# A change to a kernel

A Trainium2 kernel in raw Bass. Each change is traced through the code before it is run; then its result is given, and at the end why.

## The inputs

The reference program's inputs, by name, type and shape:

~~~text
L0_attn_x: float32 [8, 512, 128]
L0_attn_W_in: float32 [4, 128, 776]
L0_attn_conv_w: float32 [4, 512, 4]
L0_attn_conv_b: float32 [4, 512]
L0_attn_dt_bias: float32 [4, 8]
L0_attn_A_log: float32 [4, 8]
L0_attn_D: float32 [4, 8]
L0_attn_gate_norm_w: float32 [4, 256]
L0_attn_W_out: float32 [4, 256, 128]
L0_attn_block_norm_w: float32 [4, 128]
L0_attn_final_norm_w: float32 [128]
L0_ffn_norm_weight: float32 [128]
L0_ffn_router_w: float32 [8, 128]
L0_ffn_sw1: float32 [128, 512]
L0_ffn_sb1: float32 [512]
L0_ffn_sw2: float32 [512, 128]
L0_ffn_sb2: float32 [128]
L0_ffn_ew1: float32 [8, 128, 512]
L0_ffn_eb1: float32 [8, 512]
L0_ffn_ew2: float32 [8, 512, 128]
L0_ffn_eb2: float32 [8, 128]
L0_c: float32 [8, 128]
L0_wmod: float32 [128, 768]
~~~

## The kernel

This version passes the check below. Parts that the changes do not touch are left out, as marked.

~~~python
import concourse.bass as bass
from concourse import mybir
from contextlib import ExitStack
F32 = mybir.dt.float32
BF16 = mybir.dt.bfloat16
F32R = mybir.dt.float32r
ACT = mybir.ActivationFunctionType
ALU = mybir.AluOpType
AX = mybir.AxisListType
P = 128
NB, L, DM = 8, 512, 128
NL, DI, NH, HD, DS = 4, 256, 8, 32, 128
CH = 128
NC = L // CH
NE, HE = 8, 512
STEPS = NL * NB
EXPLN = "natural_log_exp_and_others"
C_WDT, C_BNW, C_CW, C_CB, C_DTB, C_NA, C_D, C_GW = 0, 32, 33, 49, 53, 54, 55, 57
NPAR = 60
NX = NE + 1
HT = HE // P
F_B1, F_B2, F_NW, F_FW, F_RW = 0, NX * HT, NX * HT + NX, NX * HT + NX + 1, NX * HT + NX + 2
NPAR2 = F_RW + NE
K_ID, K_MASK, K_SEL, K_SELX = 0, 128, 640, 1664
K_SELD, K_M1, K_M2, K_EPS5, K_EPS8, K_TRI = 1920, 1952, 1953, 1954, 1955, 1956
NCST = K_TRI + 64
W_COL = [DI, DI + P, 2 * DI, 2 * DI + DS, 0, P]
X0, X1, TB, TC = 0, 1, 2, 3
SILU_TURN = [3, 4, 0, 5]
TURN_BANK = [4, 6, 7, 4]
def wait(eng, sem, value):
    if isinstance(value, int) and value <= 0:
        return
    eng.wait_ge(sem, value)
def build(nc, x, w_in, w_out, par, cst, c_t, wmod, par2, w1, w2, out):
    ctx = ExitStack()
    with ctx:
        scope = [ctx]
        def sb(name, cols, dt=F32, parts=P):
            return scope[0].enter_context(nc.sbuf_tensor(name, [parts, cols], dt))
        def sem(name):
            return ctx.enter_context(nc.semaphore(name))
        bank = [ctx.enter_context(nc.psum_tensor(f"bank{i}", [P, 512], F32)) for i in range(8)]
        h = sb("h", NB * L)
        xT = sb("xT", NB * L)
        PAR = sb("PAR", NL * NPAR)
        CST = sb("CST", NCST)
        MOD = sb("MOD", 48)
        ident = CST[:, K_ID:K_ID + P]
        eps5, eps8 = CST[:, K_EPS5:K_EPS5 + 1], CST[:, K_EPS8:K_EPS8 + 1]
        mean128 = sb("mean128", P)
        mean256 = sb("mean256", P)
        idb, onesb = sb("idb", P, BF16), sb("onesb", P, BF16)
        maskb = sb("maskb", 512, BF16)
        selb = sb("selb", 1024, BF16)
        selxb = sb("selxb", 256, BF16)
        ones_row = sb("ones_row", P)
        PAR2 = sb("PAR2", NPAR2)
        RAW = [sb(f"RAW{w}", NX * HE) for w in range(2)]
        scope[0] = ExitStack()
        xin = sb("xin", NB * L)
        bst, mv, rstd, lnv = sb("bst", 32 * 6), sb("mv", 64), sb("rstd", 32), sb("lnv", 32)
        cT, cS, wm = sb("cT", NB), sb("cS", NB), sb("wm", 6 * DM)
        gsg = sb("gsg", 16)
        scope[0].close()
        scope[0] = ctx
# ... lines 67 to 72 left out
        CT = sb("CT", L, BF16, parts=32)
# ... lines 74 to 78 left out
        nselb = sb("nselb", 1024, BF16)
        WA = [sb(f"WA{t}", P) for t in range(6)]
        WDT = sb("WDT", 32)
        WO_raw = sb("WO_raw", 2 * DM)
        sqh, lnm, rB, hn = sb("sqh", L), sb("lnm", L), sb("rB", L), sb("hn", L)
        cv = [sb(f"cv{t}", L) for t in range(4)]
        xbc = [sb(f"xbc{t}", L) for t in range(4)]
        zraw = [sb(f"zraw{t}", L) for t in range(2)]
        u, ax, ex, ln1 = sb("u", P), sb("ax", P), sb("ex", P), sb("ln1", P)
        dt_, dA, cum, r1, r2 = sb("dt_", P), sb("dA", P), sb("cum", P), sb("r1", P), sb("r2", P)
        p0, p1, p2 = sb("p0", P, BF16), sb("p1", P, BF16), sb("p2", P, BF16)
        ecs, wdec, spend = sb("ecs", P), sb("wdec", P), sb("spend", 32, BF16)
        P4 = sb("P4", L, BF16, parts=32)
        DTW, dec = sb("DTW", 2 * P + 32), sb("dec", 32)
        xtok = [sb(f"xtok{c}", 384) for c in range(NC)]
        dtx = [sb(f"dtx{c}", DI) for c in range(NC)]
        xw = [sb(f"xw{c}", DI) for c in range(NC - 1)]
        E = [sb(f"E{g}", 512) for g in range(2)]
        M = [sb(f"M{i}", 512) for i in range(4)]
        S = [None] + [sb(f"S{c}", DI) for c in range(1, NC)]
        E2 = [sb(f"E2_{t}", 384) for t in range(2)]
        zs = sb("zs", 2 * 2 * L)
        yt = [sb(f"yt{t}", L) for t in range(2)]
        ti = [sb(f"ti{t}", 384) for t in range(2)]
        WO = sb("WO", 2 * DM)
# ... lines 104 to 109 left out
        WH = [sb(f"WH{w}", NX * HE, F32R) for w in range(2)]
        WL = [sb(f"WL{w}", NX * HE, F32R) for w in range(2)]
# ... lines 112 to 115 left out
        def prep_bank(n):
            return bank[0 if isinstance(n, int) and n == 0 else 7]
        s_x = [sem(f"x{q}_in") for q in range(4)]
        s_cst, s_par, s_mod = sem("cst_in"), sem("par_in"), sem("mod_in")
        const_v, const_p = sem("const_v"), sem("const_p")
        bn_v, rstd_a, xn_v, xt_mm, xt_ev = sem("bn_v"), sem("rstd_a"), sem("xn_v"), sem("xt_mm"), sem("xt_ev")
        xr_mm = sem("xr_mm")
        cs_a, mod_mm, mod_v = sem("cs_a"), sem("mod_mm"), sem("mod_v")
        wa = [sem(f"wa{t}") for t in range(6)]
        zc_a, dec_a = sem("zc_a"), sem("dec_a")
        tap_v = [sem(f"tap{t}_v") for t in range(4)]
        s_wo, p4_in = sem("wo_in"), sem("p4_in")
        wdt_a, hup, sqh_a, ms_mm, rb_a, hn_v = sem("wdt_a"), sem("hup"), sem("sqh_a"), sem("ms_mm"), sem("rb_a"), sem("hn_v")
        dt_mm, pj_mm, silu_a, dtc_v, dta_a, tr_mm = sem("dt_mm"), sem("pj_mm"), sem("silu_a"), sem("dtc_v"), sem("dta_a"), sem("tr_mm")
        g_mm, t_mm, t_ev, d_mm, e_a, m_v, y_mm = sem("g_mm"), sem("t_mm"), sem("t_ev"), sem("d_mm"), sem("e_a"), sem("m_v"), sem("y_mm")
        px_p, st_mm, s_v, e2_mm, e2_a, yi_mm = sem("px_p"), sem("st_mm"), sem("s_v"), sem("e2_mm"), sem("e2_a"), sem("yi_mm")
        fin_v, fin_p, wos_a = sem("fin_v"), sem("fin_p"), sem("wos_a")
        sq_a, ss_mm, ry_a, out_mm, o_v = sem("sq_a"), sem("ss_mm"), sem("ry_a"), sem("out_mm"), sem("o_v")
        s_ffw, s_out = sem("ffw_in"), sem("out_done")
        wh_a, wl_v, wl_p, c3_v = sem("wh_a"), sem("wl_v"), sem("wl_p"), sem("c3_v")
        pa, pv, pm_mm = sem("prep_a"), sem("prep_v"), sem("prep_mm")
        u_mm, r_a, hi_v, lo_v, dn_mm = sem("u_mm"), sem("r_a"), sem("hi_v"), sem("lo_v"), sem("dn_mm")
        bc_mm, b2_v = sem("bc_mm"), sem("b2_v")
        cb_mm, eo_a, ec_v, acc_p, fo_v, ft_mm, ob_a = [sem(n) for n in ("cb_mm", "eo_a", "ec_v", "acc_p", "fo_v", "ft_mm", "ob_a")]
        def steps(eng, body):
            body(0, A=True, B=False, C=False, N=True)
            body(1, A=True, B=True, C=False, N=True)
            body(2, A=True, B=True, C=True, N=True)
            with eng.Fori(3, STEPS - 1) as k:
                body(k, A=True, B=True, C=True, N=True)
            body(STEPS - 1, A=True, B=True, C=True, N=False)
            body(STEPS, A=False, B=True, C=True, N=False)
            body(STEPS + 1, A=False, B=False, C=True, N=False)
        def blocks(eng, body):
            body(0, prep=True)
            body(1, prep=True)
            with eng.Fori(2, NB - 1) as b:
                body(b, prep=True)
            body(NB - 1, prep=False)
        block = ctx.enter_context(nc.Block())
        @block.sync
        def _(sp):
            def rows(src, at, n):
                return src[bass.ds(at, P * n)].rearrange("(p n) -> p n", n=n)
            def load_input(q):
                sp.dma_start(xin[:, q * 1024:(q + 1) * 1024].rearrange("p (n d) -> p n d", d=DM),
                             x[q * 1024:(q + 1) * 1024, :].rearrange("(n p) d -> p n d", p=P)).then_inc(s_x[q], 16)
            load_input(0)
            sp.dma_start(CST[:, :], cst).then_inc(s_cst, 16)
            sp.dma_start(cT[:, :], c_t).then_inc(s_mod, 16)
            sp.dma_start(wm[:, :], wmod).then_inc(s_mod, 16)
            for q in range(1, 4):
                load_input(q)
            sp.dma_start(PAR[:, :], par).then_inc(s_par, 16)
            for t in range(6):
                sp.dma_start(WA[t][:, :], rows(w_in, t * P * P, P)).then_inc(wa[t], 16)
            sp.dma_start(PAR2[:, :], par2).then_inc(s_ffw, 16)
            for w, src in enumerate((w1, w2)):
                sp.dma_start(RAW[w][:, :], src).then_inc(s_ffw, 16)
            def body(k, A, B, C, N):
                if B:
                    j = k - 1
                    at_j = sp.snap(j // NB * (2 * DM * P))
                    wait(sp, wos_a, 2 * j)
                    sp.dma_start(WO_raw[:, :], rows(w_out, at_j, 2 * DM)).then_inc(s_wo, 16)
                if N:
                    at = [sp.snap((k + 1) // NB * (6 * P * P) + t * P * P) for t in range(6)]
                for t in range(6):
                    if N:
                        wait(sp, pj_mm, 6 * k + t + 1)
                        sp.dma_start(WA[t][:, :], rows(w_in, at[t], P)).then_inc(wa[t], 16)
                if A:
                    if B:
                        wait(sp, d_mm, 8 * k)
                    wait(sp, dtc_v, 11 * k + 9)
                    for c in range(NC):
                        sp.dma_start(P4[:, c * CH:(c + 1) * CH], p2[32 * c:32 * c + 32, :]).then_inc(p4_in, 16)
            steps(sp, body)
            sp.wait_ge(s_ffw, 48)
            def store(b):
                first_row = sp.snap(b * L)
                sp.wait_ge(ob_a, b + 1)
                sp.dma_start(out[bass.ds(first_row, L), :].rearrange("(s p) d -> p s d", p=P),
                             ob.rearrange("p (s d) -> p s d", s=4)).then_inc(s_out, 16)
            store(0)
            with sp.Fori(1, NB) as b:
                store(b)
            sp.wait_ge(s_out, 16 * NB)
        @block.tensor
        def _(pe):
# ... lines 206 to 208 left out
            for i in range(6):
                ins = mm(bank[4][:, 8 * i:8 * i + 8], wm[:, i * DM:(i + 1) * DM], cS[:, :], start=True, stop=True)
            ins.then_inc(mod_mm, 1)
            pe.wait_ge(s_cst, 16)
            for q in range(4):
                pe.wait_ge(s_x[q], 16)
                for odd in range(2):
                    wait(pe, xt_ev, 2 * q + odd - 1)
                    for n in range(4):
                        at = ((2 * q + odd) * 4 + n) * P
                        ins = nc.tensor.transpose(bank[2 * odd + 1][:, n * P:(n + 1) * P], xin[:, at:at + P], ident)
                    ins.then_inc(xr_mm, 1)
            def turn_input(b, odd):
                wait(pe, xn_v, b + 1)
                wait(pe, hup, b - 1)
                for n in range(4):
                    ins = nc.tensor.transpose(bank[2 + 4 * odd][:, n * P:(n + 1) * P], xn[odd][:, n * P:(n + 1) * P], ident)
                ins.then_inc(xt_mm, 1)
            for b in range(4):
                turn_input(b, b % 2)
            pe.wait_ge(const_v, 2)
            pe.wait_ge(sqh_a, 1)
            mm(bank[0][:, :], mean128[:, :], sqh[:, :], start=True, stop=True).then_inc(ms_mm, 1)
# ... lines 232 to 234 left out
            def square_mean(n):
                wait(pe, pa, 11 * n + 1)
                wait(pe, pv, 25 * n)
                mm(prep_bank(n)[:, :], mean128[:, :], sqf[:, :], start=True, stop=True).then_inc(pm_mm, 1)
            def mean(n):
                wait(pe, pv, 25 * n + 2)
                wait(pe, pa, 11 * n + 2)
                wait(pe, ob_a, n - 1)
                mm(prep_bank(n)[:, :], mean128[:, :], xT[:, bass.ds(n * L, L)], start=True, stop=True).then_inc(pm_mm, 1)
            def variance(n):
                wait(pe, pa, 11 * n + 4)
                mm(prep_bank(n)[:, :], mean128[:, :], sqf[:, :], start=True, stop=True).then_inc(pm_mm, 1)
            def square_mean_2(n):
                wait(pe, pa, 11 * n + 7)
                mm(prep_bank(n)[:, :], mean128[:, :], sqf[:, :], start=True, stop=True).then_inc(pm_mm, 1)
            def logits(n):
                wait(pe, pv, 25 * n + 6)
                for c in range(4):
                    ins = mm(prep_bank(n)[:, 8 * c:8 * c + 8], nT[:, c * P:(c + 1) * P], PAR2[:, F_RW:F_RW + NE],
                             start=True, stop=True)
                ins.then_inc(pm_mm, 1)
            NEXT = {9: square_mean, 15: mean, 19: variance, 25: square_mean_2, 31: logits}
            prepare = list(NEXT.values())
            def body(k, A, B, C, N):
                j, i2 = k - 1, k - 2
                if B and not A:
# ... lines 261 to 264 left out
                    for e in range(NX):
                        ins = mm(bank[1][:, e:e + 1], RAW[1][:, e * HE + (HT - 1) * P:(e + 1) * HE],
                                 PAR2[:, F_B1 + HT * e + HT - 1:F_B1 + HT * e + HT], start=True, stop=True)
                    ins.then_inc(bc_mm, 1)
                if A:
                    wait(pe, hn_v, k + 1)
                    wait(pe, wdt_a, k + 1)
                    wait(pe, s_v, 5 * j - 2)
                    for c in range(NC):
                        ins = mm(bank[4][32 * c:32 * c + 32, 0:CH], WDT[:, :], hn[:, c * CH:(c + 1) * CH],
                                 start=True, stop=True, tile_position=(0, 32 * c))
                    ins.then_inc(dt_mm, 1)
                def project(t):
                    wait(pe, wa[t], 16 * (k + 1))
                    wait(pe, tap_v[t - 2], 4 * (k + 1))
                    mm(bank[t % 2][:, :], WA[t][:, :], hn[:, :], start=True, stop=True).then_inc(pj_mm, 1)
                def square_mean():
                    wait(pe, sq_a, 2 * (i2 + 1))
                    if B:
                        wait(pe, t_ev, 4 * j + 2)
                    else:
                        wait(pe, fin_v, 4 * (i2 + 1))
                    mm(bank[6][:, :], mean256[:, :], sqy[0][:, :], start=True, stop=False)
                    mm(bank[6][:, :], mean256[:, :], sqy[1][:, :], start=False, stop=True).then_inc(ss_mm, 1)
                def project_out():
                    wait(pe, wos_a, 2 * (i2 + 1))
                    if B:
                        wait(pe, t_ev, 4 * j + 3)
                    mm(bank[7][:, :], WO[:, 0:DM], y2[0][:, :], start=True, stop=False)
                    mm(bank[7][:, :], WO[:, DM:2 * DM], y2[1][:, :], start=False, stop=True).then_inc(out_mm, 1)
                def turn(c):
                    if c == 0:
                        if A:
                            wait(pe, dtc_v, 11 * k + 1)
                        else:
                            wait(pe, s_v, 5 * j - 2)
                    elif c == 1:
                        wait(pe, fin_v, 4 * j - 3)
                    elif c == 2:
                        wait(pe, fin_v, 4 * j - 2)
                    else:
                        wait(pe, t_ev, 4 * j + 1)
                    for n, t in enumerate((X0, X1, TB)):
                        ins = nc.tensor.transpose(bank[TURN_BANK[c]][:, n * P:(n + 1) * P],
                                                  xbc[t][:, c * CH:(c + 1) * CH], ident)
                    ins.then_inc(t_mm, 1)
                def decays(c):
                    for g in range(2):
                        i = 2 * c + g
                        if i >= 2:
                            wait(pe, e_a, 8 * j + i - 1)
                        else:
                            if i == 0:
                                wait(pe, p4_in, 64 * (j + 1))
                            wait(pe, fin_v, 4 * j - 1 + g)
                        dst = bank[2 + g]
                        pc = P4[:, c * CH:(c + 1) * CH]
                        mm(dst[:, :], idb[:, :], maskb[:, :], start=True, stop=False)
                        mm(dst[:, :], pc, nselb[0:32, g * 512:(g + 1) * 512], start=False, stop=False)
                        for n in range(4):
                            hh = 4 * g + n
                            ins = mm(dst[:, n * P:(n + 1) * P], selb[0:32, hh * P:(hh + 1) * P], pc,
                                     start=False, stop=(n == 3))
                        ins.then_inc(d_mm, 1)
                def within(c):
                    wait(pe, m_v, 8 * j + 2 * c + 2)
                    wait(pe, px_p, 7 * j + 2 * c + 1)
                    if c == 0 and C:
                        wait(pe, ry_a, 2 * i2 + 1)
                        wait(pe, o_v, i2 + 1)
                    elif c == 0:
                        wait(pe, t_ev, 4 * j + 3)
                    for hh in range(NH):
                        q = 32 * (hh % 4)
                        ins = mm(bank[6 + hh // 4][q:q + 32, c * CH:(c + 1) * CH], dtx[c][:, hh * HD:(hh + 1) * HD],
                                 M[2 * (c % 2) + hh // 4][:, (hh % 4) * CH:(hh % 4 + 1) * CH], start=True, stop=True,
                                 tile_position=(0, q))
                    ins.then_inc(y_mm, 1)
                if B:
                    decays(0)
                    wait(pe, silu_a, 6 * j + 6)
                    wait(pe, s_v, 5 * j)
                    for c in range(NC):
                        cs = slice(c * CH, (c + 1) * CH)
                        ins = mm(bank[5][:, cs], xbc[TB][:, cs], xbc[TC][:, cs], start=True, stop=True)
                    ins.then_inc(g_mm, 1)
                    for c in range(3):
                        turn(c)
# ... lines 353 to 358 left out
                def rows_of_heads(t):
                    if t == 0:
                        wait(pe, t_ev, 4 * j + 4)
                    else:
                        wait(pe, e2_a, 2 * j + 1)
                    mm(bank[4][:, 128:512], selxb[0:32, t * P:(t + 1) * P], P4[:, 128:512],
                       start=True, stop=True).then_inc(e2_mm, 1)
                if C and not B:
                    wait(pe, b2_v, 2)
                    wait(pe, pa, 11)
                    wait(pe, fin_v, 4 * STEPS)
                    network(0, 0, prep=True)
                if C:
# ... lines 372 to 408 left out
                if B:
# ... lines 410 to 413 left out
                    mm(bank[4][:, DI:2 * DI], xtok[1][:, 256:384], xw[1][:, :], start=True, stop=True).then_inc(st_mm, 1)
                    wait(pe, m_v, 8 * j + 8)
                    wait(pe, px_p, 7 * j + 6)
                    mm(bank[5][:, 0:DI], xtok[2][:, 256:384], xw[2][:, :], start=True, stop=True).then_inc(st_mm, 1)
# ... lines 418 to 424 left out
                if B:
                    wait(pe, s_v, 5 * j + 5)
                    for t in range(2):
                        wait(pe, e_a, 8 * j + 7 + t)
                        for c in range(1, NC):
                            cs = slice(c * CH, (c + 1) * CH)
# ... lines 431 to 434 left out
            def project_early(n, t):
                wait(pe, wa[t], 16 * (n + 1))
                wait(pe, hn_v, n + 1)
                mm(bank[t][:, :], WA[t][:, :], hn[:, :], start=True, stop=True).then_inc(pj_mm, 1)
# ... lines 439 to 444 left out
            def turn_weights(n):
                wait(pe, pv, 25 * n + 24)
                for c in range(4):
                    ins = nc.tensor.transpose(bank[7][:, :].bitcast(BF16)[0:32, c * P:(c + 1) * P],
                                              C3[:, 32 * c:32 * c + 32], idb[:, :])
                ins.then_inc(pm_mm, 1)
            OWN = {5: turn_weights}
# ... lines 452 to 492 left out
            def body_ff(b, prep):
                for e in range(1 if isinstance(b, int) and b == 0 else 0, NX):
                    network(b, e, prep)
# ... lines 496 to 510 left out
            def turn_out(b):
                wait(pe, fo_v, b + 1)
                for c in range(4):
                    ins = nc.tensor.transpose(bank[7][:, c * P:(c + 1) * P], fo[:, c * P:(c + 1) * P], ident)
                ins.then_inc(ft_mm, 1)
# ... lines 516 to 524 left out
        def _(act):
# ... lines 526 to 533 left out
            def take_input(first, last):
                with act.Fori(first, last) as i:
                    for odd in range(2):
                        b = 2 * i + odd
                        act.wait_ge(xr_mm, b + 1)
                        f(xT[:, bass.ds(act.snap(b * L), L)], bank[2 * odd + 1][:, :], ACT.Copy).then_inc(xt_ev, 1)
# ... lines 540 to 545 left out
            def modulate_input(b, odd):
                act.wait_ge(xt_mm, b + 1)
                f(h[:, bass.ds(act.snap(b * L), L)], bank[2 + 4 * odd][:, :], ACT.Identity, scale=MOD[:, bass.ds(b + 8, 1)],
                  bias=MOD[:, bass.ds(b, 1)]).then_inc(hup, 1)
            def norm_square(n):
                wait(act, dt_mm, n)
                f(WDT[:, :], PAR[:, bass.ds(n // NB * NPAR + C_WDT, 32)], ACT.Copy).then_inc(wdt_a, 1)
                wait(act, hup, n + 1)
                wait(act, ms_mm, n)
                f(sqh[:, :], h[:, bass.ds(n % NB * L, L)], ACT.Square).then_inc(sqh_a, 1)
            def norm_log(n):
                wait(act, ms_mm, n + 1)
                f(lnm[:, :], bank[0][:, :], ACT.Ln, bias=eps5).then_inc(rb_a, 1)
            def norm_root(n):
                wait(act, rb_a, 2 * n + 1)
                wait(act, hn_v, n)
                f(rB[:, :], lnm[:, :], ACT.Exp, scale=-0.5).then_inc(rb_a, 1)
# ... lines 563 to 572 left out
            def split(e):
                for w in range(2):
                    cs = slice(e * HE, (e + 1) * HE)
                    f(WH[w][:, cs], RAW[w][:, cs], ACT.Copy).then_inc(wh_a, 1)
            def root(n, count, eps):
                f(lnf[:, :], prep_bank(n)[:, :], ACT.Ln, bias=eps).then_inc(pa, 1)
                wait(act, pa, 11 * n + count)
                f(rf[:, :], lnf[:, :], ACT.Exp, scale=-0.5).then_inc(pa, 1)
            def square_h(n):
                if isinstance(n, int) and n == 0:
                    wait(act, hup, NB + STEPS - NB + 1)
                f(sqf[:, :], h[:, bass.ds(n * L, L)], ACT.Square).then_inc(pa, 1)
            def root_h(n):
                wait(act, pm_mm, 6 * n + 1)
                root(n, 2, eps5)
            def square_x(n):
                wait(act, pv, 25 * n + 3)
                f(sqf[:, :], nT[:, :], ACT.Square).then_inc(pa, 1)
            def root_x(n):
                wait(act, pm_mm, 6 * n + 3)
                root(n, 5, eps5)
            def square_m(n):
                wait(act, pv, 25 * n + 5)
                f(sqf[:, :], nT[:, :], ACT.Square).then_inc(pa, 1)
            def root_m(n):
                wait(act, pm_mm, 6 * n + 4)
                root(n, 8, eps8)
            def halve(n):
                wait(act, pv, 25 * n + 6)
                f(nH[:, bass.ds((n % 2) * L, L)], nT[:, :], ACT.Copy).then_inc(pa, 1)
            def exp_logits(n):
                wait(act, pm_mm, 6 * n + 5)
                f(pr[:, :], prep_bank(n)[:, 0:32], ACT.Exp, scale=-1.0).then_inc(pa, 1)
            NEXT = {2: square_h, 9: root_h, 17: square_x, 20: root_x, 23: square_m, 26: root_m, 29: halve, 32: exp_logits}
# ... lines 607 to 609 left out
                def decay_exp(i):
                    wait(act, d_mm, 8 * j + i + 1)
                    wait(act, m_v, 8 * j + i - 1)
                    f(E[i % 2][:, :], bank[2 + i % 2][:, :], ACT.Exp).then_inc(e_a, 1)
                def row_exp(t):
                    wait(act, e2_mm, 2 * j + 1 + t)
                    if t == 0:
                        wait(act, fin_v, 4 * j)
                    f(E2[t][:, :], bank[4][:, 128:512], ACT.Exp).then_inc(e2_a, 1)
                def tap(t):
                    wait(act, pj_mm, 6 * k + t + 1)
                    wait(act, silu_a, 6 * (k - 1) + SILU_TURN[t] + 1)
                    f(cv[t][:, :], bank[t % 2][:, :], ACT.Identity, scale=PAR[:, bass.ds(pk + C_CW + 4 * t + 3, 1)],
                      bias=PAR[:, bass.ds(pk + C_CB + t, 1)]).then_inc(tap_v[t], 1)
                def turned(c):
                    wait(act, t_mm, 4 * j + c + 1)
                    if c == 0:
                        wait(act, px_p, 7 * j)
                        wait(act, st_mm, 2 * j)
                    f(xtok[c][:, :], bank[TURN_BANK[c]][:, 0:384], ACT.Copy).then_inc(t_ev, 1)
# ... lines 630 to 728 left out
                    def silu(t):
                        wait(act, tap_v[t], 4 * (k + 1))
                        if t == TB:
                            wait(act, t_mm, 4 * k)
                        elif t == TC:
                            wait(act, yi_mm, 2 * k)
                        else:
                            wait(act, fin_v, 4 * (k - 1) + 1 + t)
                        f(xbc[t][:, :], cv[t][:, :], ACT.Silu).then_inc(silu_a, 1)
# ... lines 738 to 746 left out
            def finish(q, e):
                wait(act, dn_mm, HT * (q + 1))
                f(es if e == 0 else eb, bank[4 + e % 2][:, :], ACT.Identity, bias=B2[:, e:e + 1]).then_inc(eo_a, 1)
# ... lines 750 to 775 left out
            def body_ff(b, prep):
                for e in range(1 if isinstance(b, int) and b == 0 else 0, NX):
                    network(b, e, prep)
            def copy_out(b):
                wait(act, ft_mm, b + 1)
                wait(act, s_out, 16 * b)
                f(ob, bank[7][:, :], ACT.Copy).then_inc(ob_a, 1)
# ... lines 783 to 791 left out
        def _(dve):
# ... lines 793 to 823 left out
            def normalise(b, odd):
                xb = xin[:, bass.ds(b * L, L)]
                wait(dve, xt_mm, b - 1)
                for n in range(4):
                    ins = ts(xn[odd][:, n * P:(n + 1) * P], xb[:, n * P:(n + 1) * P], mv[:, bass.ds(b * 8 + 2 * n, 1)],
                             rstd[:, bass.ds(b * 4 + n, 1)], ALU.subtract, ALU.mult)
                ins.then_inc(xn_v, 1)
            normalise(0, 0)
            normalise(1, 1)
            with dve.Fori(1, NB // 2) as i:
                normalise(2 * i, 0)
                normalise(2 * i + 1, 1)
            def v(ins, n=0, own=None):
                ins.then_inc(pv, 1)
                if own:
                    wait(dve, pv, 25 * n + own)
            def four(t):
                return t[:, :].rearrange("p (s e) -> p s e", s=4)
            def pairs(t):
                return t[:, :].rearrange("p (s e f) -> p s e f", s=4, e=NE)
            def add_mamba(n):
                xb = xT[:, bass.ds(n * L, L)]
                wait(dve, pa, 11 * n + 3)
                wait(dve, pv, 25 * n - 18)
                v(stt(out=nT[:, :], in0=h[:, bass.ds(n * L, L)], scalar=gaf[:, bass.ds(n, 1)], in1=rf[:, :],
                      op0=ALU.mult, op1=ALU.mult), n, 1)
                v(tt(xb, nT[:, :], xb, ALU.add), n, 2)
            def centre(n):
                wait(dve, pm_mm, 6 * n + 2)
                v(tt(nT[:, :], xT[:, bass.ds(n * L, L)], prep_bank(n)[:, :], ALU.subtract))
            def modulate(n):
                wait(dve, pa, 11 * n + 6)
                v(tt(nT[:, :], nT[:, :], rf[:, :], ALU.mult), n, 4)
                v(ts(nT[:, :], nT[:, :], MOD[:, bass.ds(n + 32, 1)], MOD[:, bass.ds(n + 24, 1)], ALU.mult, ALU.add))
            def scale(n):
                wait(dve, pa, 11 * n + 9)
                v(stt(out=nT[:, :], in0=nT[:, :], scalar=PAR2[:, F_NW:F_NW + 1], in1=rf[:, :], op0=ALU.mult, op1=ALU.mult))
            def halve(n):
                par = bass.ds((n % 2) * L, L)
                wait(dve, pa, 11 * n + 10)
                v(tt(nL[:, par], nT[:, :], nH[:, par].bitcast(F32), ALU.subtract))
            def sigmoid(n):
                wait(dve, pa, 11 * n + 11)
                v(ts(prx[:, :], pr[:, :], 1.0, None, ALU.add), n, 8)
                v(nc.vector.reciprocal(pm[:, :], prx[:, :]), n, 9)
            def rank(n):
                inner, outer = four(pm).unsqueeze(2).to_broadcast([P, 4, NE, NE]), four(pm).unsqueeze(3).to_broadcast([P, 4, NE, NE])
                tri = CST[:, K_TRI:K_TRI + 64].rearrange("p (e f) -> p e f", e=NE).unsqueeze(1).to_broadcast([P, 4, NE, NE])
                v(tt(pairs(cgt), inner, outer, ALU.is_gt))
                v(tt(pairs(ceq), inner, outer, ALU.is_equal), n, 11)
                v(tt(pairs(ceq), pairs(ceq), tri, ALU.mult), n, 12)
            def split(e):
                cs = slice(e * HE, (e + 1) * HE)
                wait(dve, wh_a, 2 * e + 1)
                tt(WL[0][:, cs], RAW[0][:, cs], WH[0][:, cs].bitcast(F32), ALU.subtract).then_inc(wl_v, 1)
            NEXT = {10: add_mamba, 16: centre, 21: modulate, 28: scale, 30: halve, 33: sigmoid, 34: rank}
            prepare = list(NEXT.values())
            def gate_and_bias():
                dve.wait_ge(s_ffw, 48)
                tt(gaf[:, :], MOD[:, 16:24], PAR2[:, F_FW:F_FW + 1].to_broadcast([P, NB]), ALU.mult).then_inc(c3_v, 1)
                nc.vector.memset(C3[:, :], 0.0).then_inc(c3_v, 1)
                b1_last = PAR2[:, F_B1:F_B1 + NX * HT].rearrange("p (e t) -> p e t", t=HT)[:, :, HT - 1]
                ts(nb1[:, :], b1_last, -1.0, None, ALU.mult).then_inc(b2_v, 1)
                dve.wait_ge(c3_v, 2)
            def second_bias():
                dve.wait_ge(bc_mm, 1)
                tt(B2[:, :], bank[1][:, 0:NX], PAR2[:, F_B2:F_B2 + NX], ALU.add).then_inc(b2_v, 1)
            def body(k, A, B, C, N):
# ... lines 892 to 896 left out
                def step_size():
                    wait(dve, dt_mm, k + 1)
                    ts(u[:, :], bank[4][:, 0:CH], PAR[:, bass.ds(pk + C_DTB, 1)], None, ALU.add).then_inc(dtc_v, 1)
                def tap(t, s):
                    cw = pk + C_CW + 4 * t
                    src = bank[t % 2]
                    if s == 0:
                        wait(dve, pj_mm, 6 * k + t + 1)
                        wait(dve, silu_a, 6 * (k - 1) + SILU_TURN[t] + 1)
                        ts(cv[t][:, :], src[:, :], PAR[:, bass.ds(cw + 3, 1)], PAR[:, bass.ds(pk + C_CB + t, 1)],
                           ALU.mult, ALU.add).then_inc(tap_v[t], 1)
                    else:
                        wait(dve, tap_v[t], 4 * k + s)
                        stt(out=cv[t][:, s:L], in0=src[:, 0:L - s], scalar=PAR[:, bass.ds(cw + 3 - s, 1)],
                            in1=cv[t][:, s:L], op0=ALU.mult, op1=ALU.add).then_inc(tap_v[t], 1)
                def apply_decay(i):
                    c = i // 2
                    wait(dve, e_a, 8 * j + i + 1)
                    if i == 0:
                        wait(dve, g_mm, j + 1)
                    wait(dve, y_mm, 4 * j + c - 1)
                    tt(M[i % 4][:, :].rearrange("p (n t) -> p n t", n=4),
                       E[i % 2][:, :].rearrange("p (n t) -> p n t", n=4),
                       bank[5][:, c * CH:(c + 1) * CH].unsqueeze(1).to_broadcast([P, 4, CH]),
                       ALU.mult).then_inc(m_v, 1)
                def softplus():
                    wait(dve, dta_a, 5 * k + 3)
                    wait(dve, tr_mm, k)
                    stt(out=dt_[:, :], in0=u[:, :], scalar=0.0, in1=ln1[:, :], op0=ALU.max, op1=ALU.add).then_inc(dtc_v, 1)
                def step_decay():
                    wait(dve, dtc_v, 11 * k + 2)
                    ts(dA[:, :], dt_[:, :], PAR[:, bass.ds(pk + C_NA, 1)], None, ALU.mult).then_inc(dtc_v, 1)
                def running_sum():
                    wait(dve, dtc_v, 11 * k + 3)
                    nc.vector.tensor_tensor_scan(cum[:, :], ones_row[:, :], dA[:, :], 0.0, ALU.mult, ALU.add).then_inc(dtc_v, 1)
                def part_0():
                    wait(dve, dtc_v, 11 * k + 4)
                    cp(p0[:, :], cum[:, :]).then_inc(dtc_v, 1)
                def rest_1():
                    wait(dve, dtc_v, 11 * k + 5)
                    stt(out=r1[:, :], in0=p0[:, :], scalar=CST[:, K_M1:K_M1 + 1], in1=cum[:, :],
                        op0=ALU.mult, op1=ALU.add).then_inc(dtc_v, 1)
                def part_1():
                    wait(dve, dtc_v, 11 * k + 6)
                    cp(p1[:, :], r1[:, :]).then_inc(dtc_v, 1)
                def rest_2():
                    wait(dve, dtc_v, 11 * k + 7)
                    stt(out=r2[:, :], in0=p1[:, :], scalar=CST[:, K_M2:K_M2 + 1], in1=r1[:, :],
                        op0=ALU.mult, op1=ALU.add).then_inc(dtc_v, 1)
                def part_2():
                    wait(dve, dtc_v, 11 * k + 8)
                    wait(dve, p4_in, 64 * k)
                    cp(p2[:, :], r2[:, :]).then_inc(dtc_v, 1)
                def decay_to_end():
                    wait(dve, dta_a, 5 * k + 4)
                    tt(wdec[:, :], dt_[:, :], ecs[:, :], ALU.mult).then_inc(dtc_v, 1)
                def chunk_decay():
                    wait(dve, dtc_v, 11 * k + 9)
                    ts(spend[:, :], CST[:, K_SELD:K_SELD + 32], p2[:, CH - 1:CH], None, ALU.mult).then_inc(dtc_v, 1)
                def scale_out():
                    wait(dve, out_mm, i2 + 1)
                    wait(dve, ry_a, 2 * i2 + 2)
                    wait(dve, hup, NB + i2)
                    tt(o_sb[:, :], bank[7][:, :], rY[:, :], ALU.mult).then_inc(o_v, 1)
                if B:
                    pj = dve.snap(j // NB * NPAR)
                if A:
                    tap(0, 0)
                    step_size()
                    tap(0, 1)
                    tap(1, 0)
                    tap(0, 2)
                    tap(1, 1)
                    tap(0, 3)
                    tap(1, 2)
                if B:
                    apply_decay(0)
                if A:
                    softplus()
                if B:
                    apply_decay(1)
                if B and not A:
                    prepare[1](0)
                if A:
                    step_decay()
                    tap(1, 3)
                    running_sum()
                    part_0()
                if B:
# ... lines 986 to 1024 left out
                if B:
                    wait(dve, st_mm, 2 * j + 1)
                    wait(dve, yi_mm, 2 * j)
                    cp(S[1][:, :], bank[4][:, 0:DI]).then_inc(s_v, 1)
                    wait(dve, dec_a, j + 1)
                    for c in range(2, NC):
                        wait(dve, s_v, 5 * j + 2 * c - 3)
                        tt(stmp[:, :].rearrange("p (h d) -> p h d", h=NH), S[c - 1][:, :].rearrange("p (h d) -> p h d", h=NH),
                           dec[:, (c - 1) * NH:c * NH].unsqueeze(2).to_broadcast([P, NH, HD]), ALU.mult).then_inc(s_v, 1)
                        wait(dve, s_v, 5 * j + 2 * c - 2)
                        if c == 3:
# ... lines 1036 to 1041 left out
                    for t in range(2):
                        if t == 0:
                            wait(dve, y_mm, 4 * j + 4)
                        wait(dve, fin_p, 4 * j - 2 + 2 * t)
                        stt(out=yt[t][:, :], in0=xbc[t][:, :], scalar=PAR[:, bass.ds(pj + C_D + t, 1)],
                            in1=bank[6 + t][:, :], op0=ALU.mult, op1=ALU.add).then_inc(fin_v, 1)
                    for t in range(2):
                        wait(dve, yi_mm, 2 * j + 1 + t)
                        wait(dve, e2_a, 2 * j + 1 + t)
                        tt(ti[t][:, :], bank[2 + t][:, 128:512], E2[t][:, :], ALU.mult).then_inc(fin_v, 1)
            def norm_apply(n):
                wait(dve, rb_a, 2 * n + 2)
                wait(dve, pj_mm, 6 * n)
                stt(out=hn[:, :], in0=h[:, bass.ds(n % NB * L, L)], scalar=PAR[:, bass.ds(n // NB * NPAR + C_BNW, 1)],
                    in1=rB[:, :], op0=ALU.mult, op1=ALU.mult).then_inc(hn_v, 1)
            norm_apply(0)
            dve.wait_ge(s_cst, 16)
            cp(idb[:, :], ident).then_inc(const_v, 1)
            cp(maskb[:, :], CST[:, K_MASK:K_MASK + 512]).then_inc(const_v, 1)
            cp(selb[:, :], CST[:, K_SEL:K_SEL + 1024]).then_inc(const_v, 1)
            ts(nselb[:, :], CST[:, K_SEL:K_SEL + 1024], -1.0, None, ALU.mult).then_inc(const_v, 1)
            cp(selxb[:, :], CST[:, K_SELX:K_SELX + 256]).then_inc(const_v, 1)
            def rank_2(n):
                v(tt(cgt[:, :], cgt[:, :], ceq[:, :], ALU.add), n, 13)
                v(nc.vector.tensor_reduce(rnk[:, :], cgt[:, :].rearrange("p (q f) -> p q f", f=NE), AX.X, ALU.add), n, 14)
            def routing(n):
                v(stt(out=pm[:, :], in0=rnk[:, :], scalar=1.5, in1=pm[:, :], op0=ALU.is_lt, op1=ALU.mult), n, 15)
                v(nc.vector.tensor_reduce(csum[:, :], four(pm), AX.X, ALU.add), n, 16)
                v(ts(csum[:, :], csum[:, :], 1e-6, None, ALU.add), n, 17)
                v(nc.vector.reciprocal(csum[:, :], csum[:, :]), n, 18)
                v(tt(four(cmb), four(pm), csum[:, :].unsqueeze(2).to_broadcast([P, 4, NE]), ALU.mult), n, 19)
            def parts(n):
                c3 = C3[:, :].rearrange("p (s q e) -> p s q e", s=4, q=4)
                wait(dve, pm_mm, 6 * n)
                v(cp(c3[:, :, 0, :], four(cmb)), n, 20)
                v(tt(four(cr), four(cmb), c3[:, :, 0, :], ALU.subtract), n, 21)
                v(cp(c3[:, :, 1, :], four(cr)), n, 22)
                v(tt(four(cr), four(cr), c3[:, :, 1, :], ALU.subtract), n, 23)
                v(cp(c3[:, :, 2, :], four(cr)))
            def weights_in(n):
                wait(dve, pm_mm, 6 * n + 6)
                wait(dve, cb_mm, NE * n)
                v(cp(CT[:, :], bank[7][:, :].bitcast(BF16)[0:32, 0:L]))
            OWN = {0: rank_2, 1: routing, 2: parts, 6: weights_in}
            def weigh(q, b, e):
                count = NE * b + e
                wait(dve, cb_mm, count)
                wait(dve, eo_a, q + 1)
                wait(dve, acc_p, count - 1)
                tt(ec, bank[6][:, :], eb, ALU.mult).then_inc(ec_v, 1)
            def finish(b):
                wait(dve, acc_p, NE * (b + 1))
                wait(dve, ft_mm, b)
                stt(out=fo, in0=acc, scalar=MOD[:, bass.ds(b + 40, 1)], in1=xT[:, bass.ds(b * L, L)],
                    op0=ALU.mult, op1=ALU.add).then_inc(fo_v, 1)
            def network(b, e, prep):
                first = isinstance(b, int) and b == 0
                q = b * NX + e
                for t in range(HT):
# ... lines 1101 to 1113 left out
                    else:
                        neg = nb1[:, e:e + 1]
                        wait(dve, u_mm, HT * q + t + 1)
                        wait(dve, dn_mm, HT * q)
                        ts(hH[t][:, :], bank[t][:, :], neg, None, ALU.max).then_inc(hi_v, 1)
                        wait(dve, hi_v, q + 1)
                        stt(out=hL[t][:, :], in0=bank[t][:, :], scalar=neg, in1=hH[t][:, :].bitcast(F32),
# ... lines 1121 to 1125 left out
            def body_ff(b, prep):
                for e in range(1 if isinstance(b, int) and b == 0 else 0, NX):
                    network(b, e, prep)
# ... lines 1129 to 1137 left out
        def _(pool):
            tt = nc.gpsimd.tensor_tensor
            def body(k, A, B, C, N):
                j, i2 = k - 1, k - 2
                if B:
                    wait(pool, dta_a, 5 * j + 5)
                    for c in range(NC):
                        xv = xtok[c][:, 0:DI].rearrange("p (h d) -> p h d", h=NH)
                        wait(pool, t_ev, 4 * j + c + 1)
                        wait(pool, y_mm, 4 * j - 3 + c)
                        tt(dtx[c][:, :].rearrange("p (h d) -> p h d", h=NH), xv,
                           DTW[:, 32 * c:32 * c + NH].unsqueeze(2).to_broadcast([P, NH, HD]), ALU.mult).then_inc(px_p, 1)
                        if c < NC - 1:
                            if c == 0:
# ... lines 1152 to 1175 left out
            def add_expert(e, b):
                wait(pool, ec_v, NE * b + e)
                if e == 1:
                    wait(pool, eo_a, NX * b + 1)
                    wait(pool, fo_v, b)
                    tt(acc, es, ec, ALU.add).then_inc(acc_p, 1)
                else:
                    wait(pool, acc_p, NE * b + e - 1)
                    tt(acc, acc, ec, ALU.add).then_inc(acc_p, 1)
# ... lines 1185 to 1189 left out
def constants():
# ... lines 1191 to 1194 left out
    c[:, K_MASK:K_MASK + 512] = np.tile(np.where(t >= p, 0.0, -1e30), (1, 4))
# ... lines 1196 to 1237 left out
def projection(v):
    import numpy as np
    return np.stack([v["L0_attn_W_in"][:, :, c:c + P] for c in W_COL], axis=1).reshape(-1)
def kernel(**inputs):
# ... lines 1242 to 1260 left out
    args = [nc.dram_tensor(n, a.shape, mybir.dt.from_np(a.dtype), kind="ExternalInput").ap() for n, a in arrays.items()]
    out = nc.dram_tensor("out", (NB * L, DM), F32, kind="ExternalOutput").ap()
# ... lines 1263 to 1266 left out
~~~

## The check

Each version is built for the chip and then run in the instruction-level simulator with its race detector on. The run must end, and the outputs must be finite and agree with the reference within bounds. A version can fail by a data race, a semaphore race, a deadlock, NaN or inf, wrong values, a read of memory that it has not written, or a refusal by the build. The simulator fills memory that was never written with NaN and refuses most reads of bytes that still belong to an earlier tile.

## Change 1, to the kernel above

~~~diff
--- before.py
+++ after.py
@@ -51,7 +51,7 @@
         mean128 = sb("mean128", P)
         mean256 = sb("mean256", P)
         idb, onesb = sb("idb", P, BF16), sb("onesb", P, BF16)
-        maskb = sb("maskb", 512, BF16)
+        mask01 = sb("mask01", P)
         selb = sb("selb", 1024, BF16)
         selxb = sb("selxb", 256, BF16)
         ones_row = sb("ones_row", P)
@@ -88,7 +88,7 @@
         dt_, dA, cum, r1, r2 = sb("dt_", P), sb("dA", P), sb("cum", P), sb("r1", P), sb("r2", P)
         p0, p1, p2 = sb("p0", P, BF16), sb("p1", P, BF16), sb("p2", P, BF16)
         ecs, wdec, spend = sb("ecs", P), sb("wdec", P), sb("spend", 32, BF16)
-        P4 = sb("P4", L, BF16, parts=32)
+        PC, P4 = sb("PC", P, BF16), sb("P4", L, BF16, parts=32)
         DTW, dec = sb("DTW", 2 * P + 32), sb("dec", 32)
         xtok = [sb(f"xtok{c}", 384) for c in range(NC)]
         dtx = [sb(f"dtx{c}", DI) for c in range(NC)]
@@ -127,7 +127,7 @@
         s_wo, p4_in = sem("wo_in"), sem("p4_in")
         wdt_a, hup, sqh_a, ms_mm, rb_a, hn_v = sem("wdt_a"), sem("hup"), sem("sqh_a"), sem("ms_mm"), sem("rb_a"), sem("hn_v")
         dt_mm, pj_mm, silu_a, dtc_v, dta_a, tr_mm = sem("dt_mm"), sem("pj_mm"), sem("silu_a"), sem("dtc_v"), sem("dta_a"), sem("tr_mm")
-        g_mm, t_mm, t_ev, d_mm, e_a, m_v, y_mm = sem("g_mm"), sem("t_mm"), sem("t_ev"), sem("d_mm"), sem("e_a"), sem("m_v"), sem("y_mm")
+        g_mm, t_mm, t_ev, d_mm, gm_v, e_a, m_v, y_mm = sem("g_mm"), sem("t_mm"), sem("t_ev"), sem("d_mm"), sem("gm_v"), sem("e_a"), sem("m_v"), sem("y_mm")
         px_p, st_mm, s_v, e2_mm, e2_a, yi_mm = sem("px_p"), sem("st_mm"), sem("s_v"), sem("e2_mm"), sem("e2_a"), sem("yi_mm")
         fin_v, fin_p, wos_a = sem("fin_v"), sem("fin_p"), sem("wos_a")
         sq_a, ss_mm, ry_a, out_mm, o_v = sem("sq_a"), sem("ss_mm"), sem("ry_a"), sem("out_mm"), sem("o_v")
@@ -188,7 +188,8 @@
                     if B:
                         wait(sp, d_mm, 8 * k)
                     wait(sp, dtc_v, 11 * k + 9)
-                    for c in range(NC):
+                    sp.dma_start(PC[:, :], p2[:, :]).then_inc(p4_in, 16)
+                    for c in range(1, NC):
                         sp.dma_start(P4[:, c * CH:(c + 1) * CH], p2[32 * c:32 * c + 32, :]).then_inc(p4_in, 16)
             steps(sp, body)
             sp.wait_ge(s_ffw, 48)
@@ -308,26 +309,29 @@
                         ins = nc.tensor.transpose(bank[TURN_BANK[c]][:, n * P:(n + 1) * P],
                                                   xbc[t][:, c * CH:(c + 1) * CH], ident)
                     ins.then_inc(t_mm, 1)
-                def decays(c):
-                    for g in range(2):
-                        i = 2 * c + g
-                        if i >= 2:
-                            wait(pe, e_a, 8 * j + i - 1)
+                def decays(n):
+                    pair, g = 2 * (n // 2), n % 2
+                    for b in range(2):
+                        if n:
+                            wait(pe, e_a, 8 * j + 2 * n + b - 1)
                         else:
-                            if i == 0:
+                            if b == 0:
                                 wait(pe, p4_in, 64 * (j + 1))
-                            wait(pe, fin_v, 4 * j - 1 + g)
-                        dst = bank[2 + g]
-                        pc = P4[:, c * CH:(c + 1) * CH]
-                        mm(dst[:, :], idb[:, :], maskb[:, :], start=True, stop=False)
-                        mm(dst[:, :], pc, nselb[0:32, g * 512:(g + 1) * 512], start=False, stop=False)
-                        for n in range(4):
-                            hh = 4 * g + n
-                            ins = mm(dst[:, n * P:(n + 1) * P], selb[0:32, hh * P:(hh + 1) * P], pc,
-                                     start=False, stop=(n == 3))
-                        ins.then_inc(d_mm, 1)
+                            wait(pe, fin_v, 4 * j - 1 + b)
+                    for b in range(2):
+                        q = 32 * (pair + b)
+                        mm(bank[2 + b][:, :], PC[q:q + 32, :], nselb[q:q + 32, g * 512:(g + 1) * 512],
+                           start=True, stop=False, tile_position=(q, 0))
+                    for n4 in range(4):
+                        hh = 4 * g + n4
+                        for b in range(2):
+                            q = 32 * (pair + b)
+                            ins = mm(bank[2 + b][:, n4 * P:(n4 + 1) * P], selb[q:q + 32, hh * P:(hh + 1) * P],
+                                     PC[q:q + 32, :], start=False, stop=(n4 == 3), tile_position=(q, 0))
+                            if n4 == 3:
+                                ins.then_inc(d_mm, 1)
                 def within(c):
-                    wait(pe, m_v, 8 * j + 2 * c + 2)
+                    wait(pe, m_v, 8 * j + 4 * (c // 2) + 3 + c % 2)
                     wait(pe, px_p, 7 * j + 2 * c + 1)
                     if c == 0 and C:
                         wait(pe, ry_a, 2 * i2 + 1)
@@ -337,7 +341,7 @@
                     for hh in range(NH):
                         q = 32 * (hh % 4)
                         ins = mm(bank[6 + hh // 4][q:q + 32, c * CH:(c + 1) * CH], dtx[c][:, hh * HD:(hh + 1) * HD],
-                                 M[2 * (c % 2) + hh // 4][:, (hh % 4) * CH:(hh % 4 + 1) * CH], start=True, stop=True,
+                                 M[2 * (hh // 4) + c % 2][:, (hh % 4) * CH:(hh % 4 + 1) * CH], start=True, stop=True,
                                  tile_position=(0, q))
                     ins.then_inc(y_mm, 1)
                 if B:
@@ -909,16 +913,20 @@
                         wait(dve, tap_v[t], 4 * k + s)
                         stt(out=cv[t][:, s:L], in0=src[:, 0:L - s], scalar=PAR[:, bass.ds(cw + 3 - s, 1)],
                             in1=cv[t][:, s:L], op0=ALU.mult, op1=ALU.add).then_inc(tap_v[t], 1)
+                def mask_products():
+                    wait(dve, g_mm, j + 1)
+                    g4 = bank[5][:, :].rearrange("p (c t) -> p c t", c=NC)
+                    tt(g4, g4, mask01[:, :].unsqueeze(1).to_broadcast([P, NC, CH]), ALU.mult).then_inc(gm_v, 1)
                 def apply_decay(i):
-                    c = i // 2
+                    c = 2 * (i // 4) + i % 2
                     wait(dve, e_a, 8 * j + i + 1)
                     if i == 0:
-                        wait(dve, g_mm, j + 1)
+                        wait(dve, gm_v, j + 1)
                     wait(dve, y_mm, 4 * j + c - 1)
-                    tt(M[i % 4][:, :].rearrange("p (n t) -> p n t", n=4),
-                       E[i % 2][:, :].rearrange("p (n t) -> p n t", n=4),
-                       bank[5][:, c * CH:(c + 1) * CH].unsqueeze(1).to_broadcast([P, 4, CH]),
-                       ALU.mult).then_inc(m_v, 1)
+                    stt(out=M[i % 4][:, :].rearrange("p (n t) -> p n t", n=4),
+                        in0=E[i % 2][:, :].rearrange("p (n t) -> p n t", n=4), scalar=1e30,
+                        in1=bank[5][:, c * CH:(c + 1) * CH].unsqueeze(1).to_broadcast([P, 4, CH]),
+                        op0=ALU.min, op1=ALU.mult).then_inc(m_v, 1)
                 def softplus():
                     wait(dve, dta_a, 5 * k + 3)
                     wait(dve, tr_mm, k)
@@ -970,6 +978,7 @@
                     tap(0, 3)
                     tap(1, 2)
                 if B:
+                    mask_products()
                     apply_decay(0)
                 if A:
                     softplus()
@@ -1057,7 +1066,7 @@
             norm_apply(0)
             dve.wait_ge(s_cst, 16)
             cp(idb[:, :], ident).then_inc(const_v, 1)
-            cp(maskb[:, :], CST[:, K_MASK:K_MASK + 512]).then_inc(const_v, 1)
+            ts(mask01[:, :], CST[:, K_MASK:K_MASK + P], -1.0, None, ALU.is_gt).then_inc(const_v, 1)
             cp(selb[:, :], CST[:, K_SEL:K_SEL + 1024]).then_inc(const_v, 1)
             ts(nselb[:, :], CST[:, K_SEL:K_SEL + 1024], -1.0, None, ALU.mult).then_inc(const_v, 1)
             cp(selxb[:, :], CST[:, K_SELX:K_SELX + 256]).then_inc(const_v, 1)
~~~

### Trace

1. The hunks in order.
- `maskb` (512 BF16) becomes `mask01` (128 F32).
- `PC` ([128, 128] BF16) is added beside `P4`.
- Semaphore `gm_v` is added.
- The sync queue sends all of `p2` to `PC`, then chunks 1 to 3 to `P4`; there are still four increments of `p4_in`.
- `decays(n)` now does head group `g = n % 2` for chunks `pair` and `pair+1`, in banks 2 and 3, with row tiles at `q = 32 * (pair + b)`. The mask matmul is gone.
- `within` takes a new `m_v` count and a new `M` index.
- `mask_products` multiplies bank 5 in place. `apply_decay` uses a new chunk map, `gm_v`, and a `min` with 1e30.
- `mask_products` is called before `apply_decay(0)`, and `mask01` is filled in the preamble.

2. Space: `maskb` took 1024 B per partition and `mask01` takes 512, while `PC` adds 256. The sum falls by 256 B.

3. Who writes `PC`? `sp.dma_start(PC[:, :], p2[:, :])` follows `wait(sp, dtc_v, 11 * k + 9)`, the increment of `part_2`, so all 128 partitions of `p2` are present. The DMA count per step is 1 + 3 = 4, so 64. `decays(0)` waits `p4_in` at `64 * (j + 1)`: 64 for j=0 and 128 for j=1. This is the full total, as the Trainium skill's DMA page requires for data to have landed. `part_2` waits `p4_in` at `64 * k` before it overwrites `p2`.

4. Can `PC` be overwritten early? Only `decays` reads it. At step k the sync queue waits `d_mm` at `8 * k`, which is 8j+8. Each `decays(n)` adds two, at `n4 == 3` for b=0 and b=1, so four calls give 8. For k=1, eight decays of j=0 must be complete before the second transfer. `P4[:, 0:128]` is no longer filled; the printed `rows_of_heads` reads `P4[:, 128:512]` only, so no unwritten read appears there.

5. Index map. i = 2n + b: n=0 gives i=0,1 (chunks 0,1, g=0), n=1 gives i=2,3 (chunks 0,1, g=1), n=2 gives i=4,5 (chunks 2,3, g=0), and n=3 gives 6,7. `c = 2 * (i // 4) + i % 2` gives 0,1,0,1,2,3,2,3, which agrees. `M[i % 4]` is M[2g + b], and `within` reads `M[2 * (hh // 4) + c % 2]`, the same. Its wait is 8j+3, 8j+4, 8j+7, 8j+8 for c=0..3; the last products are i=2,3,6,7. Both agree.

6. Reuse of `M`. i=4 overwrites M[0], last read by `within(0)`; its wait is `y_mm` 4j+1. i=5 overwrites M[1], read by `within(1)`; the wait is 4j+2. i=6 and i=7 wait 4j+1 and 4j+2. i=0 in the next step waits 4j-1, the third `within` of the step before; i=1 waits 4j. All are right.

7. Banks 2 and 3. `decays(n)` for n≥1 waits `e_a` at 8j+2n-1 and 8j+2n, the exponentials of i=2n-2 and 2n-1, which read those banks. n=0 waits `fin_v` 4j-1 and 4j, the `ti` products of the step before. `decay_exp(i)` waits `d_mm` 8j+i+1. b=0's last matmul is issued before b=1's, and the TensorE page states that matmuls complete in program order, so the first increment means bank 2. Close.

8. Row tiles. The PSUM page warns of two row tiles writing one bank together. Here b=0 and b=1 write different banks. Bank 2 changes from q=0 to q=64 only between n=1 and n=2, behind `e_a`. Both operands start at q, which matches `tile_position=(q, 0)`, and 96 is among the allowed starts. The `start=True` matmul covers all 512 columns and 128 partitions; the four others accumulate on it. Legal.

9. Do `selb` and `nselb` rows 32 to 127 hold the selector? Both are copied over 128 partitions from `CST`, so they are written. Their values come from lines of `constants` that are left out. The selector would have to repeat every 32 rows, as `K_SELD`, `K_M1` and `K_M2` are also used over all 128 partitions. This stays an unseen point.

10. `mask_products`. It waits `g_mm` j+1, so all four products are in bank 5. It has one PSUM input, the other is `mask01` in SBUF, and its output is F32 into PSUM: legal for VectorE. `apply_decay(0)` waits `gm_v` j+1, so the read after the write on the same engine is closed; later calls follow it. The next TensorE write to bank 5 waits `m_v` 8j+8. Is `mask01` ordered? It is written before `selb` and `nselb` on the same semaphore. The TensorE wait for those constants is left out, but any wait that covers `nselb` covers `mask01`, and `g_mm` carries it back to VectorE.

11. Values. `K_MASK` is 0.0 where t≥p and -1e30 elsewhere; `is_gt` -1.0 gives 1 and 0. The bank holds cum[t] minus cum[p]. For t<p it is positive, so Exp may overflow to inf in `E`. `op0=ALU.min` with 1e30 makes it finite, and the product with a masked 0 is 0. For t≥p the exponent is not positive, so the minimum changes nothing. Neither `M` nor the outputs get inf or NaN. Whether `E` itself overflows depends on parameters that are left out. The stated demand is on the outputs.

12. Deadlock. `within(0)` now needs i=2, hence `decays(1)` issued before it; the calls are in left-out lines. With `decays(c+1)` ahead of `within(c)`, i=2 and 3 come from n=1, i=4 needs `within(0)`, and i=5 needs `within(1)`, whose 8j+4 needs only i=3. `decays(3)` needs exponentials 4 and 5, which need `m_v` 8j+4 at most. No cycle follows from the printed waits. `mask_products` waits on `g_mm` at the place where `apply_decay(0)` did.

13. Weighing: the riskiest new access is the in-place product on bank 5, closed by `wait(dve, g_mm, j + 1)` and `wait(dve, gm_v, j + 1)`. The counts, slots and banks agree. What remains is the unseen selector rows, the unseen order of calls, and an inf inside `E` that `min` removes before use. The forecast is a pass, with an intermediate inf or wrong values as the next likeliest.

Verdict before the run: it passes the check (chance of passing: 69 in 100).

### Result

The version produced NaN or inf.

~~~text
NonfiniteError: dt.float32@bank2_set:[[512, 128], [1, 512]]_acted has 1815 nonfinite elements, 2.76947021484375%
~~~

## Trying a fix

Step 11 found it: Exp may overflow where t<p. The message's `bank2` is `bank[2 + i % 2]` in `decay_exp`; 1815 of its 128 × 512 Exp results are nonfinite. The exponent must be capped before Exp; a rectifier on the same engine supplies this without new cross-engine waits.

~~~diff
--- before.py
+++ after.py
@@ -132,4 +132,5 @@
         fin_v, fin_p, wos_a = sem("fin_v"), sem("fin_p"), sem("wos_a")
         sq_a, ss_mm, ry_a, out_mm, o_v = sem("sq_a"), sem("ss_mm"), sem("ry_a"), sem("out_mm"), sem("o_v")
+        cap_a = sem("cap_a")
         s_ffw, s_out = sem("ffw_in"), sem("out_done")
         wh_a, wl_v, wl_p, c3_v = sem("wh_a"), sem("wl_v"), sem("wl_p"), sem("c3_v")
@@ -615,5 +616,7 @@
                     wait(act, d_mm, 8 * j + i + 1)
                     wait(act, m_v, 8 * j + i - 1)
-                    f(E[i % 2][:, :], bank[2 + i % 2][:, :], ACT.Exp).then_inc(e_a, 1)
+                    f(E[i % 2][:, :], bank[2 + i % 2][:, :], ACT.Relu, scale=-1.0).then_inc(cap_a, 1)
+                    wait(act, cap_a, 8 * j + i + 1)
+                    f(E[i % 2][:, :], E[i % 2][:, :], ACT.Exp, scale=-1.0).then_inc(e_a, 1)
                 def row_exp(t):
                     wait(act, e2_mm, 2 * j + 1 + t)
~~~

Relu of the negated bank, negated again by Exp's scale, gives the smaller of the difference and 0, so `E` stays at most 1 and `mask01` zeroes t<p. `cap_a` rises once per call, eight per step, and orders Exp after Relu; `e_a` keeps its counts. No SBUF is added. Left open are the selector rows from 32 up, the left-out call order, and whether the active table set accepts Relu. These leave a pass likely but not certain. Chance of passing: 76 in 100.

The patched version passed the check.

The run confirms that a capped exponent removes the inf, and the calls, selector rows and table set left open did no harm in it; the patched version was not run on a chip. The patch cures the fault and keeps the mask matmul out. It gives up a single activation per `decay_exp`: there are now two, one waiting for the other. In `apply_decay` the `ALU.min` with 1e30 no longer changes anything, since `E` is at most 1.

## Why change 1 failed

The rule comes from the check's "NaN or inf" and from the message: an inf in an activation's result fails the run, though a later instruction would remove it. Before the change `mm(dst[:, :], idb[:, :], maskb[:, :], start=True, stop=False)` protected Exp: it put -1e30 wherever t<p. On a chip the inf would likely do no harm, if VectorE's min turns it into 1e30 and `mask01` zeroes the product; that was not run.

The trace in hindsight. Step 11 went wrong. It found the mechanism, then closed it with "The stated demand is on the outputs." The check also lists "NaN or inf" among the ways to fail, without limiting it to the outputs.

It also left the size to unseen parameters. The exact inputs are not printed, but `scalar=1e30` with `ALU.min` is useful only if `E` can become enormous, and the mask that held those places at -1e30 was removed in the same change.

Step 13 repeated the error with "an inf inside `E` that `min` removes before use".

The open point of step 9 is borne out by the patched version, which still reads `selb[q:q + 32, ...]` and `nselb[q:q + 32, ...]` and passes with right values. So is step 12's assumption about the order of the left-out calls, as the run ends. The recounts of `m_v`, `e_a`, `y_mm`, `p4_in` and the 256 B saving hold.

To carry over. When a causal mask moves from before an exponential to after it, check the sign and size of the exponent at the masked places, and whether the check refuses an inf at the activation itself; a later clamp does not prevent it.
